# A change to a kernel

A Trainium2 kernel in raw Bass. Each change is traced through the code before it is run; then its result is given, and at the end why.

## The inputs

From the reference program:

~~~python
kernel_name = 'mk_vit_tower_d2_tok_img768_r4_1c9512'
~~~

The reference program's inputs, by name, type and shape:

~~~text
x: float32 [16, 3, 96, 96]
L0_tok_W_proj: float32 [192, 768]
L0_tok_b_proj: float32 [192]
L0_attn_gamma: float32 [192]
L0_attn_beta: float32 [192]
L0_attn_w_qkv: float32 [192, 2304]
L0_attn_w_out: float32 [768, 192]
L0_attn_b_out: float32 [192]
L0_ffn_w_in: float32 [1024, 192]
L0_ffn_g_in: float32 [192]
L0_ffn_w_out: float32 [192, 512]
L0_ffn_g_out: float32 [512]
L1_attn_qkv_weight: float32 [576, 192]
L1_attn_q_bias: float32 [192]
L1_attn_v_bias: float32 [192]
L1_attn_proj_weight: float32 [192, 192]
L1_attn_proj_bias: float32 [192]
L1_attn_ttt_lr_weight: float32 [12, 1, 192]
L1_attn_ttt_lr_bias: float32 [12, 1]
L1_attn_ttt_norm_weight: float32 [12, 16]
L1_attn_ttt_norm_bias: float32 [12, 16]
L1_attn_W1: float32 [12, 16, 16]
L1_attn_b1: float32 [12, 1, 16]
L1_ffn_gate_w: float32 [8, 192]
L1_ffn_w13: float32 [8, 1024, 192]
L1_ffn_w2: float32 [8, 192, 512]
L1_ffn_norm_w: float32 [8, 192]
~~~

## The kernel

This version passes the check below. Parts that the changes do not touch are left out, as marked.

~~~python
import math
from contextlib import ExitStack
import numpy as np
import concourse.bass as bass
from concourse import mybir
F32, BF16, F16, U32 = mybir.dt.float32, mybir.dt.bfloat16, mybir.dt.float16, mybir.dt.uint32
ALU, ACT, AX = mybir.AluOpType, mybir.ActivationFunctionType, mybir.AxisListType
B, NP, D = 16, 36, 192
T = B * NP
CPP = 768
KC = CPP // 128
NT = -(-T // 128)
HF = D // 2
# ... lines 14 to 16 left out
FH = 512
TH, TD = 12, 16
# ... lines 19 to 24 left out
MAGIC = 12582912.0
# ... lines 26 to 32 left out
def rows_of(i):
    return min(128, T - 128 * i)
def tower(nc, d, out, stage=99):
    ctx = ExitStack()
    with ctx:
        def sb(name, shape, dt=F32):
            return ctx.enter_context(nc.sbuf_tensor(name, shape, dt))
        def sem(name):
            return ctx.enter_context(nc.semaphore(name))
# ... lines 42 to 62 left out
        def carve(at, *dims, rows=128, dt=F32):
            n = int(np.prod(dims))
            w = n if dt == F32 else (n + 1) // 2
            assert at[0] + w <= A2W, (at, w)
            v = arena[0:rows, at[0]:at[0] + w]
            at[0] += w
            if dt != F32:
                v = v.bitcast(dt)
            if len(dims) == 2:
                v = v.rearrange("p (a b) -> p a b", a=dims[0])
            if len(dims) == 3:
                v = v.rearrange("p (a b c) -> p a b c", a=dims[0], b=dims[1])
            if len(dims) == 4:
                v = v.rearrange("p (a b c e) -> p a b c e", a=dims[0], b=dims[1], c=dims[2])
            return v
        at = [0]
        xpT = carve(at, 2, KC, T, dt=F16)
        aoT = xpT
        x16 = carve([0], 2, 2, T, rows=HF, dt=F16)
        v_sb = carve(at, NT, AH, AD, 2, dt=F16)
        qT = carve(at, 2, HP, T + 64 - NP, dt=F16)
        woT = carve(at, 2, HP, D, dt=F16)
        P = carve(at, 3, 432)
# ... lines 86 to 93 stand in the diff
        xi = carve(at, NT, D, dt=BF16)
        xiT = carve(at, 2, T, rows=HF, dt=BF16)
        at = [0]
        QK = carve(at, TT, 2 * D, rows=TR)
        CZ = carve(at, TT, 2 * D + TH, rows=TR)
# ... lines 99 to 108 left out
        at = [0]
# ... lines 110 to 136 left out
        xc = sb("xc", [128, NT, D])
        xnT = sb("xnT", [HF, 2, TT * TR])
        rows = sb("rows", [128, NROW])
        def row(name, r=128):
            o, n = ROWS[name]
            return rows[0:r, o:o + n]
# ... lines 143 to 156 left out
        wb = sb("wb", [HF, 2, 2 * D + TH])
        wkn = sb("wkn", [HF, 2, D])
        w1s = sb("w1s", [HF, 2, TD])
        bdw1 = sb("bdw1", [HF, 2, HF])
# ... lines 161 to 163 left out
        arg, rs, half_ = sb("arg", [128, 2 * NT]), sb("rs", [128, 2 * NT]), sb("mhalf", [128, 2 * NT])
        mx, sm, ri = sb("mx", [128, 2, AH]), sb("sm", [128, 2, AH]), sb("ri", [128, 2, AH])
        am, c1, qs = sb("am", [128, NT]), sb("c1", [128, NT]), sb("qs", [128, NT])
        am2, c2, ssq = sb("am2", [128, NT]), sb("c2", [128, NT]), sb("ssq", [128, NT])
        wsum, mw, sw, mwd = sb("wsum", [128, 2]), sb("mw", [128, 2]), sb("sw", [128, 2]), sb("mwd", [128, 2])
# ... lines 169 to 174 left out
        ones, nmagic = sb("ones", [128, 1]), sb("nmagic", [128, 1])
        kw = sb("kw", [128, NT])
        free = [sem(f"bank{i}_evacuated") for i in range(8)]
        full = [sem(f"bank{i}_filled") for i in range(8)]
        dve_s, act_s, pool_s, pe_s = sem("dve_step"), sem("act_step"), sem("pool_step"), sem("pe_step")
        ln_arg, ln_pow, ln_x = sem("ln_arg"), sem("ln_pow"), sem("ln_x")
        ld = {}
        def loaded(name):
            if name not in ld:
                ld[name] = sem(f"loaded_{name}")
            return ld[name]
        zeroed, idb_made = sem("zeroed"), sem("identity_bf16")
        v_stored, vbd_loaded = sem("v_stored"), [sem(f"v_of_pair{p}_loaded") for p in range(PAIRS)]
# ... lines 188 to 193 stand in the diff
        split_hi, split_lo = sem("split_hi"), sem("split_lo")
        x_hi, x_lo, wv_hi, wv_lo, wqk_hi, wqk_lo, wo_hi, wo_lo = (sem(n) for n in (
            "patch_hi", "patch_lo", "wv_hi", "wv_lo", "wqk_hi", "wqk_lo", "wo_hi", "wo_lo"))
        xn_f, xn_hi, xn_lo, q_hi, k_hi, v_hi, p_hi, p_lo, ao_hi = (sem(n) for n in (
            "xn_scaled", "xn_hi", "xn_lo", "q_hi", "k_hi", "v_hi", "p_hi", "p_lo", "ao_hi"))
        h_done = sem("h_done")
        tt_z, tt_sq, tt_var, tt_sqrt, tt_sig, tt_g, tt_gm = (sem(n) for n in (
            "ttt_z", "ttt_square", "ttt_var", "ttt_sqrt", "ttt_sigmoid", "ttt_grad", "ttt_masked"))
        tt_w1n, tt_qb, tt_zb, tt_out = sem("ttt_w1n"), sem("ttt_q_plus_beta"), sem("ttt_zb"), sem("ttt_out")
        mk_done, pos_done, lam, ex1, cw_done, xs_done = (sem(n) for n in (
            "mask_done", "pos_done", "logit_gap", "gap_exp", "cw_done", "xs_done"))
        oh_done, oht_done, z_f, z_done, sil, actf_done, act_done, yp_done = (sem(n) for n in (
            "onehot", "onehotT", "z_scaled", "z_split", "moe_silu", "act_f", "act_split", "y_split"))
        acth = sem("act_hi")
        fin, stored = sem("fin"), sem("stored")
        use, count = {}, [0] * 8
        ring = [0, list(range(8))]
        def plan(*key, at=None):
            if at is None:
                at = ring[1][ring[0] % len(ring[1])]
                ring[0] += 1
            use[key] = (at, count[at])
            count[at] += 1
        for i in range(NT):
            plan("embed", i)
        for i in range(NT):
            plan("xnT", i)
        for i in range(NT):
            for c in range(2):
                plan("v", i, c)
        for hp in range(HP):
            if hp == 0:
                plan("wmean")
            for n in range(2):
                plan("k", hp, n)
            for n in range(2):
                plan("q", hp, n)
        for s in range(PAIRS + 3):
            if s < PAIRS:
                plan("S", s)
            if 0 <= s - 2 < PAIRS:
                plan("PT", s - 2, 0)
                plan("PT", s - 2, 1)
            if 0 <= s - 3 < PAIRS:
                plan("PV", s - 3)
        for i in range(NT):
            plan("wo", i)
        for i in range(NT):
            plan("xiT", i)
# ... lines 243 to 252 stand in the diff
            plan("B", t)
            plan("A", t)
        for t in range(TT):
            plan("QT", t)
        for t in range(TT + 1):
            if t < TT:
                plan("gW", t, 0)
                plan("gW", t, 1)
                plan("gb", t)
            if t >= 1:
                plan("Z", t - 1)
        for t in range(TT):
            plan("oT", t)
        for i in range(NT):
            plan("proj", i)
        for i in range(NT):
            plan("x2T", i)
        plan("logits")
        plan("pos")
        ring = [0, [3, 4, 5, 6, 7]]
        for b in range(3):
            plan("acc", b, at=b)
        for s in range(E + 1):
            if s < E:
                plan("posb", s, 0)
                plan("posb", s, 1)
                plan("z", s)
            if s >= 1:
                plan("y", s - 1)
# ... lines 282 to 287 left out
        def claim(eng, *key):
            b, n = use[key]
            if n:
                eng.wait_ge(free[b], n)
            return bank[b]
        def wait_full(eng, *key):
            b, n = use[key]
            eng.wait_ge(full[b], n + 1)
            return bank[b]
        def wait_evac(eng, *key):
            b, n = use[key]
            eng.wait_ge(free[b], n + 1)
        def fills(ins, *key):
            ins.then_inc(full[use[key][0]], 1)
        def frees(ins, *key):
            ins.then_inc(free[use[key][0]], 1)
        class Steps:
            def __init__(self, eng, s):
                self.eng, self.s, self.n = eng, s, 0
            def do(self, ins):
                ins.then_inc(self.s, 1)
                self.n += 1
            def settle(self):
                if self.n:
                    self.eng.wait_ge(self.s, self.n)
            def then(self, ins):
                self.do(ins)
                self.settle()
        def split_high(act, e):
            if e == 0:
                wait_full(act, "PV", PAIRS - 1)
            act.wait_ge(loaded("e13"), 16 * (e + 1))
            act.wait_ge(loaded("e2"), 16 * (e + 1))
            nc.scalar.activation(w13p[e][:, 0], stage13, ACT.Copy).then_inc(split_hi, 1)
            nc.scalar.activation(w2p[e][:, 0], stage2[:], ACT.Copy).then_inc(split_hi, 1)
        def split_low(pool, e):
            pool.wait_ge(split_hi, 2 * e + 2)
            nc.gpsimd.tensor_tensor(w13p[e][:, 1], stage13, w13p[e][:, 0], ALU.subtract).then_inc(split_lo, 1)
            nc.gpsimd.tensor_tensor(w2p[e][:, 1], stage2[:], w2p[e][:, 0], ALU.subtract).then_inc(split_lo, 1)
        block = ctx.enter_context(nc.Block())
        @block.sync
        def _(sp):
            def load(dst, name, src=None):
                sp.dma_start(dst, d[name] if src is None else src).then_inc(loaded(name), 16)
            for k in range(KC):
                sp.dma_start(xraw[:, k, :], d["xT"][:, k, :]).then_inc(loaded(f"x{k}"), 16)
                sp.dma_start(wpraw[:, k, :], d["wpT"][:, k, :]).then_inc(loaded(f"x{k}"), 16)
# ... lines 335 to 362 left out
            if stage >= 4:
                for e in range(E):
# ... lines 365 to 369 left out
                    sp.dma_start(stage13, d["w13"][:, e]).then_inc(loaded("e13"), 16)
                    sp.dma_start(stage2[:], d["w2"][:, e]).then_inc(loaded("e2"), 16)
            for i in range(NT):
                r = rows_of(i)
                sp.wait_ge(fin, i + 1)
                sp.dma_start(out[128 * i:128 * i + r, :], h[0:r, i, :]).then_inc(stored, 16)
            sp.wait_ge(stored, 16 * NT)
            for name in ("rows", "idf", "cols", "wv", "wq", "wk", "w_in", "w_out2", "woT", "idh", "tri", "iota", "iota8", "slot", "bmask", "bmaskT", "bd", "nw", "wvT", "wkn", "w1s", "wpj", "gateT", "wa", "lrT"):
                sp.wait_ge(loaded(name), 16)
        @block.tensor
        def _(pe):
            mm, tr = nc.tensor.matmul, nc.tensor.transpose
# ... lines 382 to 392 left out
            pe.wait_ge(loaded("idh"), 16)
            def x_transposed(key, ln):
                pe.wait_ge(loaded("idf"), 16)
# ... lines 396 to 435 left out
            for s in range(PAIRS + 3):
# ... lines 437 to 454 left out
                if 0 <= p < PAIRS:
# ... lines 456 to 459 left out
                    for hp in range(HP):
                        for x in range(2):
                            for n, (a_, w_) in enumerate(PARTS):
                                ins = mm(bk[:, 72 * hp + NP * x:72 * hp + NP * x + NP], Vbd[:, 2 * p + x, hp].rearrange("p y c x -> p (y c) x")[:, :, w_],
                                         PT[:, p % 2, a_, 128 * hp + 64 * x:128 * hp + 64 * x + NP], start=n == 0, stop=n == 2)
                    fills(ins, "PV", p)
            pe.wait_ge(wo_lo, 1)
            for i in range(NT):
                r = rows_of(i)
                wait_evac(pe, "PV", min(PAIRS - 1, (128 * (i + 1) - 1) // 72))
                bk = claim(pe, "wo", i)
                for hp in range(HP):
                    for n, (a_, w_) in enumerate(PARTS):
                        ins = mm(bk[0:r, 0:D], aoT[:, a_, hp, 128 * i:128 * i + r], woT[:, w_, hp, :],
                                 start=hp + n == 0, stop=hp == HP - 1 and n == 2)
                fills(ins, "wo", i)
            if stage < 2:
                return
            pe.wait_ge(idb_made, 1)
            for i in range(NT):
                r = rows_of(i)
                bk = claim(pe, "xiT", i)
                pe.wait_ge(q_ready, i + 1)
                bv = bk[0:HF, :].bitcast(BF16)
                for j in range(2):
                    ins = tr(bv[:, 128 * j:128 * j + r], xi[0:r, i, HF * j:HF * j + HF], idb[0:r, 0:r])
                fills(ins, "xiT", i)
            pe.wait_ge(wq_done, 2)
            for i in range(NT):
                r = rows_of(i)
                wait_evac(pe, "xiT", i)
                for key, o in (("gate", FH), ("up", 0)):
                    bk = claim(pe, key, i)
# ... lines 493 to 498 stand in the diff
                pe.wait_ge(yi_done, i + 1)
                bv = bk[:, :].bitcast(BF16)
                for m in range(4):
                    ins = tr(bv[:, 128 * m:128 * m + r], yi[0:r, i % 2, 128 * m:128 * m + 128], idb[0:r, 0:r])
                fills(ins, "yiT", i)
                wait_evac(pe, "yiT", i)
                bk = claim(pe, "down", i)
                for m in range(4):
                    ins = mm(bk[0:r, 0:D], yiT[:, i % 2, m, 0:r], w2q[:, m, :], start=m == 0, stop=m == 3)
# ... lines 508 to 521 stand in the diff
            pe.wait_ge(loaded("lrT"), 16)
            for i in range(NT):
                wait_evac(pe, "x1T", i)
            for t in range(TT):
                for key, w, n in (("B", wb, 2 * D + TH), ("A", wa, 2 * D)):
                    bk = claim(pe, key, t)
                    for j in range(2):
                        ins = mm(bk[0:TR, 0:n], xnT[:, j, TR * t:TR * t + TR], w[:, j, :], start=j == 0, stop=j == 1)
                    fills(ins, key, t)
            for t in range(TT):
                wait_evac(pe, "A", t)
                bk = claim(pe, "QT", t)
                for j in range(2):
                    ins = tr(bk[0:HF, TR * j:TR * j + TR], QK[:, t, HF * j:HF * j + HF], idf[0:TR, 0:TR])
                fills(ins, "QT", t)
            pe.wait_ge(loaded("bmask"), 16)
            pe.wait_ge(loaded("bmaskT"), 16)
            for t in range(TT + 1):
                if t < TT:
                    pe.wait_ge(tt_gm, t + 1)
                    for j in range(2):
                        bk = claim(pe, "gW", t, j)
                        ins = mm(bk[0:HF, 0:G3 * HF], QK[:, t, D + HF * j:D + HF * j + HF], Gm[:, t % 2, :, HF * j:HF * j + HF],
                                 start=True, stop=True)
                        fills(ins, "gW", t, j)
                    bk = claim(pe, "gb", t)
                    ins = mm(bk[0:G3, 0:D], bmask[:, :], GG[:, t, :], start=True, stop=True)
                    fills(ins, "gb", t)
# ... lines 550 to 569 left out
            pe.wait_ge(loaded("wpj"), 16)
# ... lines 571 to 580 left out
            pe.wait_ge(loaded("gateT"), 16)
# ... lines 582 to 590 left out
            pe.wait_ge(loaded("tri"), 16)
# ... lines 592 to 644 left out
            def down(e):
# ... lines 646 to 679 left out
        def _(dve):
            st_ = Steps(dve, dve_s)
            v = nc.vector
            def stats(i, A, c, second=None):
                r = rows_of(i)
                st_.then(v.bn_stats(st[0:r, i, :], h[0:r, i, :]))
                st_.then(v.bn_aggr(mv[0:r, i, :], st[0:r, i, :]))
                if second:
                    st_.do(v.tensor_scalar(arg[0:r, NT + i:NT + i + 1], mv[0:r, i, 1:2], *second, ALU.mult, ALU.add))
                v.tensor_scalar(arg[0:r, i:i + 1], mv[0:r, i, 1:2], A, c, ALU.mult, ALU.add).then_inc(ln_arg, 1)
            def normalise(n, i, last=True):
                r = rows_of(i)
                dve.wait_ge(ln_pow, n)
                ins = v.tensor_scalar(xc[0:r, i, :], h[0:r, i, :], mv[0:r, i, 0:1], rs[0:r, i:i + 1], ALU.subtract, ALU.mult)
                if last:
                    ins.then_inc(ln_x, 1)
                return ins
            for k in range(KC):
                dve.wait_ge(x_hi, 2 * k + 2)
                v.tensor_tensor(xpT[:, 1, k, :], xraw[:, k, :], xpT[:, 0, k, :], ALU.subtract).then_inc(x_lo, 1)
                v.tensor_tensor(wp16[:, 1, k, :], wpraw[:, k, :], wp16[:, 0, k, :], ALU.subtract).then_inc(x_lo, 1)
            dve.wait_ge(loaded("rows"), 16)
# ... lines 702 to 711 left out
            v.tensor_tensor(wqkv[:, 1, :, 1536:], wqkvraw[:, :, 1536:], wqkv[:, 0, :, 1536:], ALU.subtract).then_inc(wv_lo, 1)
            for i in range(NT):
                r = rows_of(i)
                dve.wait_ge(xn_hi, i + 1)
                v.tensor_tensor(x16[:, 1, :, 128 * i:128 * i + r], xnT[:, :, 128 * i:128 * i + r],
                                x16[:, 0, :, 128 * i:128 * i + r], ALU.subtract).then_inc(xn_lo, 1)
            dve.wait_ge(loaded("w_in"), 16)
            dve.wait_ge(loaded("w_out2"), 16)
            v.tensor_reduce(wsum[0:HF, 0:1], stage13[:, :, :], AX.XY, ALU.add, apply_absolute_value=True).then_inc(wq_part, 1)
            v.tensor_reduce(wsum[:, 1:2], stage2[:, :, :], AX.XY, ALU.add, apply_absolute_value=True).then_inc(wq_part, 1)
# ... lines 722 to 728 left out
            dve.wait_ge(loaded("idf"), 16)
# ... lines 730 to 737 left out
            for hp in range(HP):
                if hp == 2:
                    st_.then(v.tensor_scalar(stage2[:], stage2[:], sw[:, 1:2], 1.0, ALU.mult, ALU.min))
                    v.tensor_scalar(stage2[:], stage2[:], -1.0, MAGIC, ALU.max, ALU.add).then_inc(wq_sum, 1)
                if hp == 3:
                    st_.then(v.tensor_scalar(stage13[:], stage13[:], sw[0:HF, 0:1], 1.0, ALU.mult, ALU.min))
                if hp == 4:
                    v.tensor_scalar(stage13[:], stage13[:], -1.0, MAGIC, ALU.max, ALU.add).then_inc(wq_sum, 1)
# ... lines 746 to 762 left out
            for s in range(PAIRS + 3):
                p = s - 2
                if 0 <= p < PAIRS:
# ... lines 766 to 768 left out
                    v.tensor_tensor(P16[:, p % 2, 1, :], P[:, p % 3, :], P16[:, p % 2, 0, :], ALU.subtract).then_inc(p_lo, 1)
                if s < PAIRS:
                    bk = wait_full(dve, "S", s)
                    sv = bk[:, 0:432].rearrange("p (h k) -> p h k", k=NP)
                    st_.then(v.tensor_reduce(mx[:, s % 2, :], sv, AX.X, ALU.max))
                    if s >= 3:
                        dve.wait_ge(p_lo, s - 2)
                    frees(v.tensor_tensor(P[:, s % 3, :].rearrange("p (h k) -> p h k", k=NP), sv,
                                          mx[:, s % 2, :].unsqueeze(2).broadcast_to([128, AH, NP]), ALU.subtract), "S", s)
                p = s - 1
                if 0 <= p < PAIRS:
                    dve.wait_ge(exped, p + 1)
                    st_.then(v.tensor_reduce(sm[:, p % 2, :], P[:, p % 3, :].rearrange("p (h k) -> p h k", k=NP), AX.X, ALU.add))
                    if p >= 2:
                        dve.wait_ge(normed, p - 1)
                    v.reciprocal(ri[:, p % 2, :], sm[:, p % 2, :]).then_inc(rinved, 1)
                p = s - 2
                if 0 <= p < PAIRS:
# ... lines 787 to 789 left out
                    frees(v.tensor_copy(PT[:, p % 2, 1, :], bk[0:72, :].bitcast(F16)[:, 0:768]), "PT", p, 1)
                p = s - 3
                if 0 <= p < PAIRS:
                    bk = wait_full(dve, "PV", p)
                    dve.wait_ge(ao_hi, p + 1)
                    o = slice(72 * p, 72 * p + 72)
                    frees(v.tensor_tensor(aoT[:, 1, :, o], bk[:, 0:432].rearrange("p (h q) -> p h q", h=HP), aoT[:, 0, :, o],
                                          ALU.subtract), "PV", p)
            dve.wait_ge(hbias, 1)
            for i in range(NT):
                r = rows_of(i)
# ... lines 801 to 860 stand in the diff
            st_.then(v.tensor_scalar(wmean[:, :], wmean[:, :], 1.0 / TD, None, ALU.mult))
            st_.then(v.tensor_tensor(w1s[:, :, :], w1s[:, :, :], wmean[:, :].unsqueeze(2).broadcast_to([HF, 2, TD]), ALU.subtract))
            for j in range(2):
                ins = v.tensor_tensor(bdw1[:, j, :].rearrange("p (a b) -> p a b", b=TD),
# ... lines 865 to 868 left out
            ins.then_inc(bdw1_done, 1)
            st_.do(v.tensor_tensor(wb[:, :, 0:D], wa[:, :, D:2 * D], wb[:, :, D:2 * D], ALU.subtract))
            st_.do(v.tensor_tensor(gam2[:], row("tg", TR), row("tg", TR), ALU.mult))
            st_.do(v.tensor_copy(rowa[:, 0:D], row("qb", TR)))
            st_.do(v.memset(rowa[:, D:2 * D], 0.0))
            st_.do(v.tensor_tensor(rowb[:, 0:D], row("tb", TR), row("vb", TR), ALU.subtract))
            st_.do(v.tensor_reduce(b1m[:], row("b1", TR).rearrange("p (a b) -> p a b", b=TD), AX.X, ALU.add))
            st_.do(v.tensor_copy(rowb[:, 2 * D:], row("lrb", TR)))
            st_.settle()
            st_.do(v.tensor_scalar(b1m[:], b1m[:], 1.0 / TD, None, ALU.mult))
            st_.do(v.tensor_tensor(rowb[:, 0:D], rowb[:, 0:D], row("tg", TR), ALU.mult))
            for j in range(2):
                st_.do(v.tensor_tensor(wb[:, j, 0:D], wb[:, j, 0:D], row("tg", HF), ALU.mult))
            st_.settle()
# ... lines 883 to 892 stand in the diff
                bk = wait_full(dve, "A", t)
                frees(v.tensor_tensor(QK[:, t, :], bk[0:TR, 0:2 * D], rowa[:, :], ALU.add), "A", t)
            NH3 = 3 * TH
            def heads(ap, n):
# ... lines 897 to 901 left out
            def rstd(n, k):
                a, b_, c_ = heads(hv[0], n), heads(hv[1], n), heads(hv[2], n)
                dve.wait_ge(tt_sq, k)
                st_.then(v.tensor_reduce(a, flat(SQ, n), AX.X, ALU.add))
                v.tensor_scalar(a, a, 1.0 / TD, 1e-6, ALU.mult, ALU.add).then_inc(tt_var, 1)
                dve.wait_ge(tt_sqrt, k)
                st_.then(v.reciprocal(b_, b_))
                st_.then(v.tensor_tensor(c_, b_, b_, ALU.mult))
                st_.then(v.tensor_tensor(c_, c_, a, ALU.mult))
                st_.then(v.tensor_scalar(c_, c_, -0.5, 1.5, ALU.mult, ALU.add))
# ... lines 912 to 953 left out
            for n in range(2):
# ... lines 955 to 960 left out
                v.tensor_tensor(x3, x3, CZ[:, 3 * n:3 * n + 3, 0:D], ALU.add).then_inc(tt_out, 1)
            dve.wait_ge(hbias, 2)
            for i in range(NT):
# ... lines 964 to 967 left out
                if stage < 4:
                    st_.then(v.tensor_copy(xc[0:r, i, :], h[0:r, i, :]))
                    v.tensor_copy(h[0:r, i, :], xc[0:r, i, :]).then_inc(fin, 1)
# ... lines 971 to 976 left out
            for i in range(NT):
                r = rows_of(i)
                dve.wait_ge(pow2, NT + i + 1)
# ... lines 980 to 997 left out
            v.tensor_tensor(wts[:, :, 0], top[:, :, 1], top[:, :, 0], ALU.subtract).then_inc(lam, 1)
            st_.settle()
            st_.then(v.tensor_copy(topf[:], topi[:]))
            dve.wait_ge(loaded("iota8"), 16)
# ... lines 1002 to 1006 left out
            v.tensor_tensor(mk16[:], m1[:], m2[:], ALU.add).then_inc(mk_done, 1)
# ... lines 1008 to 1016 left out
            v.tensor_tensor(cwp[:, 1], cw[:], cwp[:, 0], ALU.subtract).then_inc(cw_done, 1)
# ... lines 1018 to 1030 left out
            dve.wait_ge(loaded("iota"), 16)
            dve.wait_ge(loaded("slot"), 16)
# ... lines 1033 to 1048 left out
            def z_split(e):
# ... lines 1050 to 1053 left out
                v.tensor_tensor(zp[:, 1], zf[:, :, :], zp[:, 0], ALU.subtract).then_inc(z_done, 1)
            onehots(0)
            for s in range(E + 1):
                if s < E:
                    z_split(s)
                if s >= 1:
# ... lines 1060 to 1070 left out
                    v.tensor_tensor(yp[:, 1], yf[:, :, :], yp[:, 0], ALU.subtract).then_inc(yp_done, 1)
                if s < E:
# ... lines 1073 to 1085 left out
                    v.tensor_tensor(actp[:, 1], actf[:, :, :], actp[:, 0], ALU.subtract).then_inc(act_done, 1)
# ... lines 1087 to 1091 left out
            for i in range(NT):
                r = rows_of(i)
                bk = wait_full(dve, "acc", i // 2)
                v.tensor_tensor(h[0:r, i, :], bk[0:r, D * (i % 2):D * (i % 2) + D], h[0:r, i, :], ALU.add).then_inc(fin, 1)
        @block.scalar
        def _(act):
            st_ = Steps(act, act_s)
            a = nc.scalar.activation
            for k in range(KC):
                act.wait_ge(loaded(f"x{k}"), 32)
                a(xpT[:, 0, k, :], xraw[:, k, :], ACT.Copy).then_inc(x_hi, 1)
                a(wp16[:, 0, k, :], wpraw[:, k, :], ACT.Copy).then_inc(x_hi, 1)
            act.wait_ge(loaded("cols"), 16)
            act.wait_ge(loaded("wv"), 16)
            a(wqkv[:, 0, :, 1536:], wqkvraw[:, :, 1536:], ACT.Copy).then_inc(wv_hi, 1)
            act.wait_ge(loaded("wk"), 16)
            a(wqkv[:, 0, :, 768:1536], wqkvraw[:, :, 768:1536], ACT.Copy).then_inc(wqk_hi, 1)
            for i in range(NT):
                r = rows_of(i)
                bk = wait_full(act, "xnT", i)
                for j in range(2):
                    ins = a(xnT[:, j, 128 * i:128 * i + r], bk[0:HF, 128 * j:128 * j + r], ACT.Identity,
                            scale=cols[:, j:j + 1], bias=cols[:, 2 + j:3 + j])
                frees(ins, "xnT", i)
                wait_evac(act, "xnT", i)
                a(x16[:, 0, :, 128 * i:128 * i + r], xnT[:, :, 128 * i:128 * i + r], ACT.Copy).then_inc(xn_hi, 1)
            act.wait_ge(loaded("wq"), 16)
            a(wqkv[:, 0, :, 0:768], wqkvraw[:, :, 0:768], ACT.Copy).then_inc(wqk_hi, 1)
            for i in range(NT):
                r = rows_of(i)
                for c in range(2):
                    bk = wait_full(act, "v", i, c)
                    a(v_sb[0:r, i, 6 * c:6 * c + 6, :, 0], bk[0:r, 0:384].rearrange("p (h c) -> p h c", h=6),
                      ACT.Copy).then_inc(v_hi, 1)
            act.wait_ge(zeroed, 1)
            for hp in range(HP):
                if hp == 4:
                    act.wait_ge(wq_sum, 1)
                    a(w2q[:], stage2[:], ACT.Identity, bias=nmagic[:, 0:1]).then_inc(wq_done, 1)
# ... lines 1131 to 1137 left out
                for n in range(2):
                    bk = wait_full(act, "q", hp, n)
                    a(qT[:, 0, hp, 288 * n:288 * n + 288], bk[:, 0:288], ACT.Copy, scale=AD ** -0.5).then_inc(q_hi, 1)
            act.wait_ge(wq_sum, 2)
            a(wiq[:], stage13[:], ACT.Identity, bias=nmagic[0:HF, 0:1]).then_inc(wq_done, 1)
            for s in range(PAIRS + 3):
# ... lines 1144 to 1147 left out
                if 0 <= p < PAIRS:
# ... lines 1149 to 1151 left out
                    frees(a(PT[:, p % 2, 0, :], bk[0:72, :].bitcast(F16)[:, 0:768], ACT.Copy), "PT", p, 0)
                p = s - 1
                if 0 <= p < PAIRS:
# ... lines 1155 to 1157 left out
                    a(P16[:, p % 2, 0, :], P[:, p % 3, :], ACT.Copy).then_inc(p_hi, 1)
                p = s - 3
                if 0 <= p < PAIRS:
                    bk = wait_full(act, "PV", p)
                    a(aoT[:, 0, :, 72 * p:72 * p + 72], bk[:, 0:432].rearrange("p (h q) -> p h q", h=HP),
                      ACT.Copy).then_inc(ao_hi, 1)
                if s == 4:
                    act.wait_ge(loaded("woT"), 16)
                    a(woT[:, 0], woraw, ACT.Copy).then_inc(wo_hi, 1)
            if stage < 2:
                return
            moe = stage >= 4
            if moe:
# ... lines 1171 to 1204 stand in the diff
                frees(a(xnT[:, :, 128 * i:128 * i + r], bk[0:HF, 0:256].rearrange("p (j n) -> p j n", j=2)[:, :, 0:r],
                        ACT.Copy), "x1T", i)
            for n in range(2):
                for t in range(3 * n, 3 * n + 3):
                    wait_evac(act, "B", t)
                a(SQ[:, 3 * n:3 * n + 3, :], CZ[:, 3 * n:3 * n + 3, D:2 * D], ACT.Square).then_inc(tt_sq, 1)
            for n in range(2):
                a(sig[:, 3 * n:3 * n + 3, :], CZ[:, 3 * n:3 * n + 3, 2 * D:], ACT.Sigmoid).then_inc(tt_sig, 1)
            def roots(k):
                n = k % 2
                act.wait_ge(tt_var, k + 1)
                a(hv[1][:, n * 36:n * 36 + 36], hv[0][:, n * 36:n * 36 + 36], ACT.Sqrt).then_inc(tt_sqrt, 1)
# ... lines 1217 to 1223 stand in the diff
                for j in range(2):
                    ins = a(q_blocks(j, t), bk[0:HF, TR * j:TR * j + TR].rearrange("p (b k) -> p b k", k=NP), ACT.Copy)
                frees(ins, "QT", t)
            act.wait_ge(loaded("bmask"), 16)
            def zb(u):
# ... lines 1229 to 1231 left out
                frees(a(GG[:, u, :], bk[0:TR, 0:D], ACT.Copy), "Z", u)
            for t in range(TT + 1):
                if t < TT:
# ... lines 1235 to 1237 left out
                    for b in range(G3):
                        ins = a(Gm[:, t % 2, b, :], GG[:, t, :], ACT.Copy, scale=bmask[:, b:b + 1])
                        if b < G3 - 1:
                            st_.do(ins)
                    ins.then_inc(tt_gm, 1)
# ... lines 1243 to 1256 stand in the diff
            if stage < 4:
                return
            for i in range(NT):
                r = rows_of(i)
                bk = wait_full(act, "x2T", i)
                if i == 0:
# ... lines 1263 to 1269 stand in the diff
                if s >= 1:
                    act.wait_ge(oht_done, s)
                for c in range(2):
                    bk = wait_full(act, "posb", s, c)
                    n = (384, T - 384)[c]
                    frees(a(posb[:, 384 * c:384 * c + n], bk[0:SH, 0:n], ACT.Copy), "posb", s, c)
# ... lines 1276 to 1280 left out
                for j in range(2):
                    st_.do(a(zf[:, j, :], bk[0:HF, CAP * j:CAP * j + CAP], ACT.Copy, scale=nw[:, j, s:s + 1]))
                frees(a(cws[:, s % 2, :], bk[0:SH, 2 * CAP:2 * CAP + 2], ACT.Copy), "z", s)
                for rnd in range(2):
                    bk = wait_full(act, "g", s, rnd)
                    if s >= 1:
                        wait_evac(act, "u", s - 1, rnd)
                    frees(a(sgm[:, rnd, :], bk[:, 0:2 * CAP], ACT.Silu), "g", s, rnd)
                wait_evac(act, "u", s, 0)
                wait_evac(act, "u", s, 1)
# ... lines 1291 to 1298 stand in the diff
            g = nc.gpsimd
            g.memset(half_[:], -0.5).then_inc(pool_s, 1)
            st_.n += 1
# ... lines 1302 to 1307 stand in the diff
            g.memset(arenaK[:, 0:K_W], 0.0).then_inc(zeroed, 1)
            def power(sem_in, n, i, o, sem_out):
                r = rows_of(i)
                pool.wait_ge(sem_in, n)
                g.tensor_tensor(rs[0:r, o + i:o + i + 1], arg[0:r, o + i:o + i + 1], half_[0:r, 0:1], ALU.pow).then_inc(sem_out, 1)
            for i in range(NT):
                power(ln_arg, i + 1, i, 0, ln_pow)
            for n in range(2):
                pool.wait_ge(wqk_hi, n + 1)
                o = slice(768 - 768 * n, 1536 - 768 * n)
                g.tensor_tensor(wqkv[:, 1, :, o], wqkvraw[:, :, o], wqkv[:, 0, :, o], ALU.subtract).then_inc(wqk_lo, 1)
# ... lines 1319 to 1323 left out
            pool.wait_ge(loaded("rows"), 16)
            for i in range(NT):
                r = rows_of(i)
                ins = g.tensor_tensor(h[0:r, i, :], h[0:r, i, :], row("b_out", r), ALU.add)
# ... lines 1328 to 1330 left out
            for p in range(PAIRS):
# ... lines 1332 to 1334 left out
                if p == 4:
                    pool.wait_ge(wo_hi, 1)
                    g.tensor_tensor(woT[:, 1], woraw, woT[:, 0], ALU.subtract).then_inc(wo_lo, 1)
            if stage < 2:
                return
            for i in range(NT):
# ... lines 1341 to 1356 stand in the diff
            for i in range(NT):
                r = rows_of(i)
                ins = g.tensor_tensor(h[0:r, i, :], h[0:r, i, :], row("pb", r), ALU.add)
# ... lines 1360 to 1367 stand in the diff
                ins = g.tensor_tensor(CZ[:, t, 0:D], QK[:, t, 0:D], row("tb", TR), ALU.add)
                if t < TT - 1:
                    st_.do(ins)
# ... lines 1371 to 1384 stand in the diff
    c = np.ascontiguousarray
    def tiles(a, p):
        return c(a.reshape(a.shape[0] // p, p, *a.shape[1:]).swapaxes(0, 1))
    patches = x["x"].reshape(B, 3, 6, 16, 6, 16).transpose(1, 3, 5, 0, 2, 4).reshape(CPP, T)
# ... lines 1389 to 1394 left out
    return {
# ... lines 1396 to 1405 left out
        "wkn": tiles(qkv[D:2 * D], HF),
# ... lines 1407 to 1411 left out
        "w13": c(x["L1_ffn_w13"].transpose(2, 0, 1).reshape(2, HF, E, 2 * FH).transpose(1, 2, 0, 3)),
# ... lines 1413 to 1436 left out
~~~

## The check

Each version is built for the chip and then run in the instruction-level simulator with its race detector on. The run must end, and the outputs must be finite and agree with the reference within bounds. A version can fail by a data race, a semaphore race, a deadlock, NaN or inf, wrong values, a read of memory that it has not written, or a refusal by the build. The simulator fills memory that was never written with NaN and refuses most reads of bytes that still belong to an earlier tile.

## Change 1, to the kernel above

~~~diff
--- before.py
+++ after.py
@@ -86,8 +86,8 @@
         P16 = carve(at, 2, 2, 432, dt=F16)
         PT = carve(at, 2, 2, 768, rows=72, dt=F16)
         at = [KC * T]
-        y = carve(at, 2, FH)
-        sg = carve(at, 2, FH)
+        y = carve(at, 3, FH)
+        sg = carve(at, 4, FH)
         junk = carve(at, FH)
         yi = carve(at, 2, FH, dt=BF16)
         yiT = carve(at, 2, 4, 128, dt=BF16)
@@ -188,6 +188,7 @@
         subbed, exped, rinved, normed, hbias = sem("subbed"), sem("exped"), sem("rinved"), sem("normed"), sem("hbias")
         q_ready, silu_done, y_done, sq_done, arg2, pow2, yi_done = (sem(n) for n in (
             "xi_quantised", "silu_done", "y_done", "ysq_done", "y_arg", "y_pow", "yi_quantised"))
+        x_round, y_round, yg_done = sem("xi_rounded"), sem("y_rounded"), sem("y_times_g")
         wq_part, wq_sum, wq_done = sem("weight_sums"), sem("weights_rounded"), sem("weights_quantised")
         stage_free = sem("stage_free")
         bdw1_done, wz_sum = sem("bdw1_done"), sem("wz_sum")
@@ -243,10 +244,10 @@
         for i in range(NT):
             plan("gate", i)
             plan("up", i)
+        plan("wz")
         for i in range(NT):
             plan("yiT", i)
             plan("down", i)
-        plan("wz")
         for i in range(NT):
             plan("x1T", i)
         for t in range(TT):
@@ -493,6 +494,14 @@
                     for j in range(2):
                         ins = mm(bk[0:r, :], xiT[:, j, 128 * i:128 * i + r], wiq[:, j, o:o + FH], start=j == 0, stop=j == 1)
                     fills(ins, key, i)
+            bk = claim(pe, "wz")
+            pe.wait_ge(bdw1_done, 1)
+            pe.wait_ge(loaded("wkn"), 16)
+            for c in range(2):
+                for j in range(2):
+                    ins = mm(bk[0:HF, D * c + HF * j:D * c + HF * j + HF], wkn[:, j, HF * c:HF * c + HF], bdw1[:, j, :],
+                             start=True, stop=True)
+            fills(ins, "wz")
             for i in range(NT):
                 r = rows_of(i)
                 bk = claim(pe, "yiT", i)
@@ -508,14 +517,6 @@
                 fills(ins, "down", i)
             if stage < 3:
                 return
-            bk = claim(pe, "wz")
-            pe.wait_ge(bdw1_done, 1)
-            pe.wait_ge(loaded("wkn"), 16)
-            for c in range(2):
-                for j in range(2):
-                    ins = mm(bk[0:HF, D * c + HF * j:D * c + HF * j + HF], wkn[:, j, HF * c:HF * c + HF], bdw1[:, j, :],
-                             start=True, stop=True)
-            fills(ins, "wz")
             x_transposed("x1T", 1)
             wait_evac(pe, "wz")
             pe.wait_ge(loaded("wa"), 16)
@@ -801,60 +802,28 @@
                 bk = wait_full(dve, "wo", i)
                 frees(v.tensor_tensor(h[0:r, i, :], bk[0:r, 0:D], h[0:r, i, :], ALU.add), "wo", i)
                 wait_evac(dve, "wo", i)
-                if stage < 2:
-                    st_.then(v.tensor_copy(xc[0:r, i, :], h[0:r, i, :]))
-                    v.tensor_copy(h[0:r, i, :], xc[0:r, i, :]).then_inc(fin, 1)
-                else:
-                    stats(i, 1.0 + 1e-6, 1e-11)
-            if stage < 2:
-                return
-            for i in range(NT):
-                r = rows_of(i)
-                st_.then(normalise(NT + i + 1, i, last=False))
-                st_.then(v.tensor_tensor(xc[0:r, i, :], xc[0:r, i, :], row("g_in", r), ALU.mult))
-                st_.then(v.tensor_reduce(am[0:r, i:i + 1], xc[0:r, i, :], AX.X, ALU.max, apply_absolute_value=True))
-                st_.then(v.tensor_scalar(am[0:r, i:i + 1], am[0:r, i:i + 1], 1e-5, None, ALU.max))
-                st_.do(v.tensor_scalar(c1[0:r, i:i + 1], am[0:r, i:i + 1], mwd[0:r, 0:1], None, ALU.mult))
-                st_.then(v.reciprocal(qs[0:r, i:i + 1], am[0:r, i:i + 1]))
-                st_.then(v.tensor_scalar(qs[0:r, i:i + 1], qs[0:r, i:i + 1], 127.0, None, ALU.mult))
-                st_.then(v.tensor_scalar(xc[0:r, i, :], xc[0:r, i, :], qs[0:r, i:i + 1], MAGIC, ALU.mult, ALU.add))
-                v.tensor_scalar(xi[0:r, i, :], xc[0:r, i, :], MAGIC, None, ALU.subtract).then_inc(q_ready, 1)
-            for i in range(NT):
-                r = rows_of(i)
-                bk = wait_full(dve, "up", i)
-                wait_evac(dve, "gate", i)
-                if i >= 2:
-                    dve.wait_ge(sq_done, i - 1)
-                frees(v.scalar_tensor_tensor(out=y[0:r, i % 2, :], in0=bk[0:r, :], scalar=c1[0:r, i:i + 1],
-                                             in1=sg[0:r, i % 2, :], op0=ALU.mult, op1=ALU.mult), "up", i)
-                wait_evac(dve, "up", i)
-                st_.then(v.tensor_tensor(sg[0:r, i % 2, :], y[0:r, i % 2, :], row("g_out", r), ALU.mult))
-                st_.then(v.tensor_reduce(am2[0:r, i:i + 1], sg[0:r, i % 2, :], AX.X, ALU.max, apply_absolute_value=True))
-                dve.wait_ge(sq_done, i + 1)
-                v.tensor_scalar(arg[0:r, NT + i:NT + i + 1], ssq[0:r, i:i + 1], 1.0 / FH, 1e-6, ALU.mult, ALU.add).then_inc(arg2, 1)
-                dve.wait_ge(pow2, i + 1)
-                rr = rs[0:r, NT + i:NT + i + 1]
-                st_.then(v.tensor_scalar(am2[0:r, i:i + 1], am2[0:r, i:i + 1], rr, 1e-5, ALU.mult, ALU.max))
-                st_.do(v.tensor_scalar(c2[0:r, i:i + 1], am2[0:r, i:i + 1], mwd[0:r, 1:2], None, ALU.mult))
-                st_.then(v.reciprocal(qs[0:r, i:i + 1], am2[0:r, i:i + 1]))
-                st_.then(v.tensor_scalar(qs[0:r, i:i + 1], qs[0:r, i:i + 1], 127.0, rr, ALU.mult, ALU.mult))
-                st_.then(v.tensor_scalar(sg[0:r, i % 2, :], sg[0:r, i % 2, :], qs[0:r, i:i + 1], MAGIC, ALU.mult, ALU.add))
-                if i >= 2:
-                    wait_full(dve, "yiT", i - 2)
-                v.tensor_scalar(yi[0:r, i % 2, :], sg[0:r, i % 2, :], MAGIC, None, ALU.subtract).then_inc(yi_done, 1)
-            for i in range(NT):
-                r = rows_of(i)
-                bk = wait_full(dve, "down", i)
-                frees(v.scalar_tensor_tensor(out=h[0:r, i, :], in0=bk[0:r, 0:D], scalar=c2[0:r, i:i + 1], in1=h[0:r, i, :],
-                                             op0=ALU.mult, op1=ALU.add), "down", i)
-                wait_evac(dve, "down", i)
-                if stage < 3:
-                    st_.then(v.tensor_copy(xc[0:r, i, :], h[0:r, i, :]))
-                    v.tensor_copy(h[0:r, i, :], xc[0:r, i, :]).then_inc(fin, 1)
-                else:
-                    stats(i, 1.0, 1e-5)
-            if stage < 3:
-                return
+                stats(i, 1.0 + 1e-6, 1e-11)
+                if i >= 1:
+                    st_.do(normalise(NT + i, i - 1, last=False))
+            st_.do(normalise(2 * NT, NT - 1, last=False))
+            for g0, g1 in ((0, 3), (3, NT)):
+                c = slice(g0, g1)
+                st_.settle()
+                for i in range(g0, g1):
+                    r = rows_of(i)
+                    st_.do(v.tensor_tensor(xc[0:r, i, :], xc[0:r, i, :], row("g_in", r), ALU.mult))
+                st_.settle()
+                for i in range(g0, g1):
+                    r = rows_of(i)
+                    st_.do(v.tensor_reduce(am[0:r, i:i + 1], xc[0:r, i, :], AX.X, ALU.max, apply_absolute_value=True))
+                st_.settle()
+                st_.then(v.tensor_scalar(am[:, c], am[:, c], 1e-5, None, ALU.max))
+                st_.do(v.tensor_scalar(c1[:, c], am[:, c], mwd[:, 0:1], None, ALU.mult))
+                st_.then(v.reciprocal(qs[:, c], am[:, c]))
+                st_.then(v.tensor_scalar(qs[:, c], qs[:, c], 127.0, None, ALU.mult))
+                for i in range(g0, g1):
+                    r = rows_of(i)
+                    v.tensor_scalar(xc[0:r, i, :], xc[0:r, i, :], qs[0:r, i:i + 1], MAGIC, ALU.mult, ALU.add).then_inc(x_round, 1)
             for name in ("w1s", "bd", "wvT", "wa", "bmask"):
                 dve.wait_ge(loaded(name), 16)
             st_.then(v.tensor_reduce(wmean[:, :], w1s[:, :, :], AX.X, ALU.add))
@@ -883,10 +852,44 @@
             st_.then(v.tensor_tensor(b1c[:].rearrange("p (a b) -> p a b", b=TD), row("b1", TR).rearrange("p (a b) -> p a b", b=TD),
                                      b1m[:].unsqueeze(2).broadcast_to([TR, TH, TD]), ALU.subtract))
             st_.then(v.tensor_copy(rowb[:, D:2 * D], b1c[:]))
-            bk = wait_full(dve, "wz")
-            frees(v.tensor_copy(wb[:, :, D:2 * D], bk[0:HF, 0:2 * D].rearrange("p (c n) -> p c n", c=2)), "wz")
-            for i in range(NT):
-                normalise(2 * NT + i + 1, i)
+            for s in range(NT + 4):
+                if s < NT:
+                    i, r = s, rows_of(s)
+                    bk = wait_full(dve, "up", i)
+                    wait_evac(dve, "gate", i)
+                    if i >= 3:
+                        dve.wait_ge(sq_done, i - 2)
+                        dve.wait_ge(yg_done, i - 2)
+                    frees(v.scalar_tensor_tensor(out=y[0:r, i % 3, :], in0=bk[0:r, :], scalar=c1[0:r, i:i + 1],
+                                                 in1=sg[0:r, i % 4, :], op0=ALU.mult, op1=ALU.mult), "up", i)
+                if 0 <= s - 1 < NT:
+                    i, r = s - 1, rows_of(s - 1)
+                    dve.wait_ge(sq_done, i + 1)
+                    v.tensor_scalar(arg[0:r, NT + i:NT + i + 1], ssq[0:r, i:i + 1], 1.0 / FH, 1e-6, ALU.mult, ALU.add).then_inc(arg2, 1)
+                    dve.wait_ge(yg_done, i + 1)
+                    st_.do(v.tensor_reduce(am2[0:r, i:i + 1], sg[0:r, i % 4, :], AX.X, ALU.max, apply_absolute_value=True))
+                if 0 <= s - 2 < NT:
+                    i, r = s - 2, rows_of(s - 2)
+                    dve.wait_ge(pow2, i + 1)
+                    rr = rs[0:r, NT + i:NT + i + 1]
+                    st_.then(v.tensor_scalar(am2[0:r, i:i + 1], am2[0:r, i:i + 1], rr, 1e-5, ALU.mult, ALU.max))
+                    st_.do(v.tensor_scalar(c2[0:r, i:i + 1], am2[0:r, i:i + 1], mwd[0:r, 1:2], None, ALU.mult))
+                    st_.then(v.reciprocal(qs[0:r, i:i + 1], am2[0:r, i:i + 1]))
+                    st_.then(v.tensor_scalar(qs[0:r, i:i + 1], qs[0:r, i:i + 1], 127.0, rr, ALU.mult, ALU.mult))
+                    v.tensor_scalar(sg[0:r, i % 4, :], sg[0:r, i % 4, :], qs[0:r, i:i + 1], MAGIC, ALU.mult, ALU.add).then_inc(y_round, 1)
+                if s == 3:
+                    bk = wait_full(dve, "wz")
+                    frees(v.tensor_copy(wb[:, :, D:2 * D], bk[0:HF, 0:2 * D].rearrange("p (c n) -> p c n", c=2)), "wz")
+                if 0 <= s - 4:
+                    i, r = s - 4, rows_of(s - 4)
+                    bk = wait_full(dve, "down", i)
+                    frees(v.scalar_tensor_tensor(out=h[0:r, i, :], in0=bk[0:r, 0:D], scalar=c2[0:r, i:i + 1], in1=h[0:r, i, :],
+                                                 op0=ALU.mult, op1=ALU.add), "down", i)
+                    wait_evac(dve, "down", i)
+                    stats(i, 1.0, 1e-5)
+                    if i >= 1:
+                        normalise(2 * NT + i, i - 1)
+            normalise(3 * NT, NT - 1)
             for t in range(TT):
                 bk = wait_full(dve, "B", t)
                 frees(v.tensor_tensor(CZ[:, t, :], bk[0:TR, 0:2 * D + TH], rowb[:, :], ALU.add), "B", t)
@@ -1171,34 +1174,39 @@
                 split_high(act, 0)
             for i in range(NT):
                 r = rows_of(i)
+                act.wait_ge(x_round, i + 1)
+                a(xi[0:r, i, :], xc[0:r, i, :], ACT.Identity, bias=nmagic[0:r, 0:1]).then_inc(q_ready, 1)
+            for i in range(NT):
+                r = rows_of(i)
                 bk = wait_full(act, "xiT", i)
                 frees(a(xiT[:, :, 128 * i:128 * i + r], bk[0:HF, :].bitcast(BF16)[:, 0:256].rearrange("p (j n) -> p j n", j=2)[:, :, 0:r],
                         ACT.Copy), "xiT", i)
-            def yit(i):
-                r = rows_of(i)
-                bk = wait_full(act, "yiT", i)
-                if i >= 2:
-                    wait_full(act, "down", i - 2)
-                frees(a(yiT[:, i % 2, :, 0:r], bk[:, :].bitcast(BF16)[:, 0:512].rearrange("p (m n) -> p m n", m=4)[:, :, 0:r],
-                        ACT.Copy), "yiT", i)
-            for i in range(NT):
-                r = rows_of(i)
-                bk = wait_full(act, "gate", i)
-                if i >= 2:
-                    act.wait_ge(yi_done, i - 1)
-                frees(a(sg[0:r, i % 2, :], bk[0:r, :], ACT.Silu, scale=c1[0:r, i:i + 1]), "gate", i)
-                wait_evac(act, "up", i)
-                a(junk[0:r, :], y[0:r, i % 2, :], ACT.Square, accum_out=ssq[0:r, i:i + 1]).then_inc(sq_done, 1)
-                act.wait_ge(sq_done, i + 1)
-                if i >= 1:
-                    yit(i - 1)
-                if moe and i == 2:
-                    split_high(act, 1)
-            yit(NT - 1)
-            if stage < 3:
-                return
+            for s in range(NT + 3):
+                if s < NT:
+                    i, r = s, rows_of(s)
+                    bk = wait_full(act, "gate", i)
+                    frees(a(sg[0:r, i % 4, :], bk[0:r, :], ACT.Silu, scale=c1[0:r, i:i + 1]), "gate", i)
+                if 0 <= s - 1 < NT:
+                    i, r = s - 1, rows_of(s - 1)
+                    wait_evac(act, "up", i)
+                    if i >= 1:
+                        act.wait_ge(sq_done, i)
+                    a(junk[0:r, :], y[0:r, i % 3, :], ACT.Square, accum_out=ssq[0:r, i:i + 1]).then_inc(sq_done, 1)
+                if 0 <= s - 3:
+                    i, r = s - 3, rows_of(s - 3)
+                    bk = wait_full(act, "yiT", i)
+                    if i >= 2:
+                        wait_full(act, "down", i - 2)
+                    frees(a(yiT[:, i % 2, :, 0:r], bk[:, :].bitcast(BF16)[:, 0:512].rearrange("p (m n) -> p m n", m=4)[:, :, 0:r],
+                            ACT.Copy), "yiT", i)
+                if 0 <= s - 2 < NT:
+                    i, r = s - 2, rows_of(s - 2)
+                    act.wait_ge(y_round, i + 1)
+                    if i >= 2:
+                        wait_full(act, "yiT", i - 2)
+                    a(yi[0:r, i % 2, :], sg[0:r, i % 4, :], ACT.Identity, bias=nmagic[0:r, 0:1]).then_inc(yi_done, 1)
             if moe:
-                split_high(act, 2)
+                split_high(act, 1)
             for i in range(NT):
                 r = rows_of(i)
                 bk = wait_full(act, "x1T", i)
@@ -1217,7 +1225,7 @@
             roots(0)
             roots(1)
             if moe:
-                split_high(act, 3)
+                split_high(act, 2)
             act.wait_ge(zeroed, 3)
             for t in range(TT):
                 bk = wait_full(act, "QT", t)
@@ -1243,14 +1251,14 @@
                 if t >= 1:
                     zb(t - 1)
                 if moe and t == 3:
-                    split_high(act, 4)
+                    split_high(act, 3)
             for n in range(2):
                 for t in range(3 * n, 3 * n + 3):
                     wait_evac(act, "Z", t)
                 a(SQ[:, 3 * n:3 * n + 3, :], GG[:, 3 * n:3 * n + 3, :], ACT.Square).then_inc(tt_sq, 1)
                 roots(2 + n)
             if moe:
-                split_high(act, 5)
+                split_high(act, 4)
             for t in range(TT):
                 bk = wait_full(act, "oT", t)
                 frees(a(xnT[:, :, TR * t:TR * t + TR], bk[0:HF, 0:2 * TR].rearrange("p (j n) -> p j n", j=2), ACT.Copy), "oT", t)
@@ -1263,7 +1271,7 @@
                     wait_full(act, "proj", NT - 1)
                 frees(a(xnT[:, :, 128 * i:128 * i + r], bk[0:HF, 0:256].rearrange("p (j n) -> p j n", j=2)[:, :, 0:r],
                         ACT.Copy), "x2T", i)
-            split_high(act, 6)
+            split_high(act, 5)
             act.wait_ge(lam, 1)
             a(wts[:, :, 1], wts[:, :, 0], ACT.Exp).then_inc(ex1, 1)
             for s in range(E):
@@ -1291,8 +1299,8 @@
                 if s >= 1:
                     wait_full(act, "y", s - 1)
                 a(actp[:, 0], actf[:, :, :], ACT.Copy).then_inc(acth, 1)
-                if s == 0:
-                    split_high(act, 7)
+                if s < 2:
+                    split_high(act, 6 + s)
         @block.gpsimd
         def _(pool):
             st_ = Steps(pool, pool_s)
@@ -1302,6 +1310,7 @@
             st_.do(g.memset(ones16[:], 1.0))
             st_.do(g.memset(ones[:], 1.0))
             st_.do(g.memset(nmagic[:], -MAGIC))
+            st_.do(g.memset(am[:], 0.0))
             st_.do(g.memset(xnT[:, :, T:], 0.0))
             st_.do(g.memset(qT[:, :, :, T:], 0.0))
             st_.settle()
@@ -1341,16 +1350,15 @@
                 power(ln_arg, NT + i + 1, i, 0, ln_pow)
             if stage >= 4:
                 split_low(pool, 0)
-            for i in range(NT):
-                power(arg2, i + 1, i, NT, pow2)
-                if stage >= 4 and i == 2:
-                    split_low(pool, 1)
-            if stage < 3:
-                return
+            for s in range(NT + 1):
+                if s < NT:
+                    i, r = s, rows_of(s)
+                    wait_evac(pool, "up", i)
+                    g.tensor_tensor(sg[0:r, i % 4, :], y[0:r, i % 3, :], row("g_out", r), ALU.mult).then_inc(yg_done, 1)
+                if s >= 1:
+                    power(arg2, s, s - 1, NT, pow2)
             for i in range(NT):
                 power(ln_arg, 2 * NT + i + 1, i, 0, ln_pow)
-            if stage >= 4:
-                split_low(pool, 2)
             wait_full(pool, "down", NT - 1)
             g.memset(QTf, 0.0).then_inc(zeroed, 1)
             pool.wait_ge(ln_x, 2 * NT)
@@ -1360,8 +1368,8 @@
                 if i < NT - 1:
                     st_.do(ins)
             ins.then_inc(hbias, 1)
-            if stage >= 4:
-                split_low(pool, 3)
+            split_low(pool, 1)
+            split_low(pool, 2)
             pool.wait_ge(tt_g, 2)
             for t in range(TT):
                 wait_evac(pool, "A", t)
@@ -1371,14 +1379,15 @@
             ins.then_inc(tt_qb, 1)
             if stage < 4:
                 return
+            split_low(pool, 3)
             split_low(pool, 4)
-            split_low(pool, 5)
             wait_full(pool, "proj", NT - 1)
             st_.then(g.memset(lg[:], 0.0))
             g.memset(posf[:], 0.0).then_inc(zeroed, 1)
             for i in range(NT):
                 power(ln_arg, 3 * NT + i + 1, i, 0, ln_pow)
                 power(ln_arg, 3 * NT + i + 1, i, NT, pow2)
+            split_low(pool, 5)
             split_low(pool, 6)
             split_low(pool, 7)
 def laid_out(x):
~~~

### Trace

1. Hunks in order.
- Arena: `y` goes from 2 to 3 slots and `sg` from 2 to 4; `junk`, `yi`, `yiT`, `xi`, `xiT` shift.
- New semaphores `x_round`, `y_round`, `yg_done`.
- `plan("wz")` and its PE block move ahead of the `yiT`/`down` loop.
- DVE: normalise is merged with the `wo` loop, and quantising is batched over tiles (0..2), (3..4) on `am`, `c1`, `qs`, `xc`. The TTT weight preparation now comes before a pipeline `for s in range(NT + 4)` on `y`, `sg`, `am2`, `c2`, `qs`, `h`.
- ACT: makes `xi` and `yi` with `nmagic`; skewed loop of NT+3 trips; the `split_high` calls move.
- Pool: memset of `am`, the multiply by `g_out`, `power` inside a loop, the `split_low` calls move.

2. Arena. T = 576, NT = 5, KC = 6, so the region starts at word 3456. `y` is 3456–4992, `sg` 4992–7040, `junk` to 7552, `yi` to 8064, `yiT` to 8576, `xi` to 9056, `xiT` to 9632. The `P`/`P16`/`PT` layout already runs past these words, so the `assert` holds. With HP = 6, `woT` begins at 10920, clear of `xi`. `aoT` ends at 3456. `CZ` (2304–4680) overlaps `y`, but DVE writes it only after waiting for `sq_done` 5 and `yg_done` 5. The `QTf` memset waits for `down` NT-1 full, which follows every use of `sg`, `yi` and `yiT`. Closed. Where `rowb`, `gam2` and `b1c` live is left out.

3. PSUM ring. Take `xiT` as banks 0–4 relative: gate0 5, up0 6, gate1 7, up1 0, gate2 1, up2 2, gate3 3, up3 4, gate4 5, up4 6, wz 7, yiT0 0, down0 1, yiT1 2, down1 3, yiT2 4, down2 5, yiT3 6, down3 7, yiT4 0, down4 1. The PE claims in that same order. down3 needs wz evacuated, which DVE does at `s == 3`; down4 needs down0 evacuated, at s = 4. Counts agree.

4. Can the pipeline lock? ACT s=2: gate2, square 1, then `y_round` 1. DVE s=2 needs gate2 evacuated, `sq_done` 2, `yg_done` 2 and `pow2` 1. Pool trip 1 gives `yg_done` 2 and then `pow2` 1 from `arg2` 1, which DVE issued in trip 1. ACT s=3 waits for yiT0, which the PE issues after `yi_done` 1. DVE s=4 waits for down0, after ACT evacuated yiT0 at s=3. DVE s=5 calls `normalise(2 * NT + 1, 0)`; Pool reaches that power after `power(arg2, 5, 4, ...)`, whose increment DVE makes earlier in trip 5. Last trips: ACT s=7 takes yiT4, DVE s=8 takes down4. No cycle.

5. Is `y` reused too soon? `up` i writes `y[i % 3]` after `sq_done` i-2 and `yg_done` i-2, which means tile i-3 is finished with by both readers. Closed.

6. Is `sg` reused too soon? Only gate4 reuses a slot, slot 0. ACT read it for `yi` 0 at s=2. At s=3 ACT waits for yiT0 full, which the PE fills only after `yi_done` 1. DVE and Pool uses lie behind `y_round` 1. Closed.

7. Batched quantising. `am[:, c]` takes all 128 partitions, while tile 4 has 64 rows. Pool's `g.memset(am[:], 0.0)` fills the rest and is settled before the `power` results on which DVE waits. The multiply and the reduce are each followed by `st_.settle()`. `qs` is settled before the rounding. `xi` waits for `x_round` i+1 and PE for `q_ready` i+1. Later writes of `qs` follow `up` 0 full, hence all of `xiT` and all roundings. Closed.

8. Expert splits. `split_high(1)` needs stage e=1 loaded. Pool's `split_low(0)` has already run, so the stage can be free; SP's exact wait is left out. Pool's 1 and 2 come after `QTf`, so `zeroed` 3 does not wait on them. ACT's 3 at t = 3 needs Pool's 2, which precedes the `tt_g` wait. 4 needs Pool's 3, after `tt_qb`. 5 needs Pool's 4, before the `proj` wait. 6 and 7, at experts 0 and 1, need Pool's 5 and 6. No cycle in the printed lines.

9. DVE's own dependencies in the pipeline. Stage s-1 ends with `st_.do(v.tensor_reduce(am2[0:r, i:i + 1], ...))`, an increment of `dve_s` with no wait. Stage s-2 starts with `st_.then(v.tensor_scalar(am2[0:r, i:i + 1], am2[0:r, i:i + 1], rr, ...))`. `then` is `do` followed by `settle`, so its wait comes after the instruction that reads `am2`. Is the reduce complete before that read?

10. A middle trip, s=3: tile 1 is read. Its reduce was issued in trip 2, ahead of that trip's `then` calls, whose `settle` covers every earlier count. Ordered. Tiles 2 to 4 close in the same way.

11. The first case: tile 0. Trip 1 issues up1, `arg` 0 and reduce 0, and stops; stage s-2 is not active at s=1, so nothing settles. Trip 2 issues up2, `arg` 1, reduce 1 and then the `tensor_scalar` on `am2[:, 0]`. Its waits are up2 full, gate2 evacuated, `sq_done` 2, `yg_done` 2 and `pow2` 1.

12. Does any of those imply reduce 0? up2 full and gate2 depend on PE and ACT work with earlier banks. `sq_done` 2 and `yg_done` 2 depend on up1's evacuation, issued before reduce 0. `pow2` 1 depends on `arg2` 1, also issued before reduce 0. No wait reaches the `dve_s` count of reduce 0. The read and rewrite of `am2[:, 0]` therefore has no completion order after the reduce's write.

13. Does queue order save it? The Trainium skill's VectorE page states that the DRAIN does not make a same-engine read-after-write safe and that a semaphore is needed. It also measured that one intervening DVE op removed the stale read on silicon, and three instructions lie between here. That makes finite, right numbers likely, but it is not a semaphore order. The kernel itself waits on DVE's own `p_lo` before rewriting `P[s % 3]`, an access a whole trip away, so distance is not treated as order. A race detector based on waits reports the pair.

14. Remaining places. `c2` and `qs` are written and then settled inside the stage. The scaling of `sg` follows settled `then` calls, so its conflict with reduce 0 is covered. `junk` is guarded by `act.wait_ge(sq_done, i)`. In the `wz` copy, `wb[:, :, D:2 * D]` was last read in a settled group, and `wz` matmuls wait for `bdw1_done` and `wkn`. These close.

15. Weighing: ring, slots and the visible semaphore chains hold, and no wrong value is expected. The one fault is the tile 0 `am2` dependency, unguarded on every schedule at trip 2. Forecast: the race detector stops the run on two DVE accesses to `am2[:, 0]`. The residual doubt is whether it accepts DVE order across three intervening instructions.

Verdict before the run: it fails with a data race (chance of passing: 13 in 100).

### Result

The version failed with a data race.

~~~text
RaceCondition: Single-core race (core 0)
READ(am2) without proper synchronization with prior op WRITE(am2) which is DVE instruction #226, but this READ is only synchronized with DVE instructions through #225.
Prior Instruction I-3617 : DVE TensorReduce wait:S[y_times_g]>=1 out=[dt.float32@am2_set:[[5, 128], [1, 1]]] in=[dt.float32@arena_2_set+4992:[[16000, 128], [1, 512]]] op=AluOpType.max axis=AxisListType.X apply_absolute_value=True  update:S[dve_step]++1
Current Instruction I-3626 : DVE TensorScalarPtr wait:S[y_pow]>=1 out=[dt.float32@am2_set:[[5, 128], [1, 1]]] in=[dt.float32@am2_set:[[5, 128], [1, 1]], dt.float32@rs_set+5:[[10, 128], [1, 1]], 0.00001] op0=AluOpType.mult reverse0=False op1=AluOpType.max reverse1=False apply_transpose=False is_tensor_scalar_addr=False is_scalar_tensor_tensor=False is_tensor_tensor_scan=False negate_second_output=False  update:S[dve_step]++1
~~~

## Trying a fix

Steps 9 to 12 found this fault: prior instruction #226 (I-3617) is reduce 0 on `am2`, current I-3626 is tile 0's `tensor_scalar`, synchronised only through #225. Its `S[y_pow]>=1` does not cover the reduce's `dve_step` increment. The read needs a `settle` before it.

~~~diff
--- before.py
+++ after.py
@@ -873,4 +873,5 @@
                     dve.wait_ge(pow2, i + 1)
                     rr = rs[0:r, NT + i:NT + i + 1]
+                    st_.settle()
                     st_.then(v.tensor_scalar(am2[0:r, i:i + 1], am2[0:r, i:i + 1], rr, 1e-5, ALU.mult, ALU.max))
                     st_.do(v.tensor_scalar(c2[0:r, i:i + 1], am2[0:r, i:i + 1], mwd[0:r, 1:2], None, ALU.mult))
~~~

The new wait covers every earlier `dve_s` increment, reduce 0 included, before `am2` is read. Those increments come from instructions already issued on DVE, and their own waits have passed, so no cycle is added and no count changes. The printed `c2`, `qs`, `sg`, `h` and `xc` chains close. The risk is a second fault in the unprinted arena carves, the order of expert stages, or later code that the stop hid. Chance of passing: 77 in 100.

The patched version passed the check.

The run confirms that the added `st_.settle()` orders the read after reduce 0, with no deadlock and no hidden second fault in the check; the patched version was not run on a chip. The patch cures the fault and keeps the whole change. In trips 2 to 5 it also waits for the newer tile's reduce, an overlap given up that the dependency does not need. The printed code shows no other place to mend.

## Why change 1 failed

The deciding rule is that a same-engine DVE read-after-write needs a semaphore wait that covers the write, or an explicit drain, before the read. It comes from the message and the Trainium skill's VectorE page. In the starting kernel, `st_.then(v.tensor_reduce(am2...))` gave that order. The page measured one intervening DVE op as enough to remove the stale read; three intervene here, so the checker alone likely objects (not run).

The trace in hindsight. The trace's forecast was right, by the right cause; steps 9 to 12 decided it. The message's `arena_2_set+4992` is the `sg` start from step 2. Step 8 rested partly on SP waits that are left out, and step 2 left open where `rowb`, `gam2` and `b1c` live. The message settles step 15's doubt: intervening DVE instructions are not an order to the checker. The patched version keeps the printed arena, ring, `am` and split arrangements of steps 2 to 8 and passed the check, though no run tested those hunks alone.

To carry over. When a serial DVE chain is skewed into a pipeline and a `then` becomes a `do`, check every trip, and above all the first, where the later stage that supplied the `settle` is still inactive. Find a wait that covers the write's completion and stands before the dependent read.
